# A change to a kernel

A Trainium2 kernel in Tile. Each change is traced through the code before it is run; then its result is given, and at the end why.

## The inputs

From the reference program:

~~~python
kernel_name = 'mk_gnn_resnorm_d1_gnn_r8_82d4e1'
~~~

The reference program's inputs, by name, type and shape:

~~~text
x: float32 [12500, 128]
src: int32 [200000]
dst: int32 [200000]
edge_attr_42: float32 [200000, 42]
edge_weight: float32 [200000]
node_vec: float32 [12500]
L0_gnn_w_rel1: float32 [10, 128, 128]
L0_gnn_root1: float32 [128, 128]
L0_gnn_b1: float32 [128]
L0_gnn_w_rel2: float32 [10, 128, 128]
L0_gnn_root2: float32 [128, 128]
L0_gnn_b2: float32 [128]
~~~

## The kernel

This version passes the check below. Parts that the changes do not touch are left out, as marked.

~~~python
from contextlib import ExitStack
import concourse.bass as bass
import concourse.tile as tile
from concourse import bass_isa, mybir
from concourse.bass import ds
from concourse.masks import make_identity
from concourse._compat import with_exitstack
F32 = mybir.dt.float32
BF16 = mybir.dt.bfloat16
I32 = mybir.dt.int32
AF = mybir.ActivationFunctionType
ALU = mybir.AluOpType
AX = mybir.AxisListType
PSUM = bass.MemoryType.PSUM
# ... lines 15 to 17 left out
P = 128
NREL = 10
EMB = 16
RS = 32
WN = 12
KW = NREL * WN
WZ = 48
WMAX = 120
SPREAD = 128
G = 16
QB = 4
# ... lines 29 to 39 left out
YB = 512
RN = 2 * YB
RW = RN + WMAX
RT = 11
# ... lines 44 to 49 left out
READY = 6
LOW = 1 << 13
TOPN = (1 << 14) - 1
OFF = 80
W = 128
# ... lines 55 to 57 left out
@with_exitstack
def rgcn_resnorm_kernel(ctx: ExitStack, tc: tile.TileContext, x, src, dst, attr, w_rel1, root1, b1,
                        w_rel2, root2, b2, out):
    nc = tc.nc
    N, C = x.shape
    E = src.shape[0]
    D = attr.shape[1]
    CE = CT * P
    NT = -(-E // P)
    NCH = -(-NT // CT)
    parts = [(t, min(QB, NT - t)) for t in range(0, NT, QB)]
    NPT = len(parts)
# ... lines 70 to 78 stand in the diff
        if k == NBLK - 1:
            return NT
        f = starts[k + 1] / N
        t = int((E * f + 5 * (E * f * (1 - f)) ** 0.5) / P) + 2
        if t >= NT:
            return NT
        return min(a + n for a, n in parts if a + n >= t)
    HALF = NT * P - E
    STEP = P * N // E
    assert STEP * E == P * N and C == P and E % GT == 0 and 0 < HALF < P and NT % CT and parts[-1][1] > 1
    assert all(s % P == 0 for s in starts)
    assert all(done_after(k) * STEP + OFF < starts[k] + RN for k in range(NBLK) if done_after(k) < NT)
    assert all(N <= starts[k] + RN for k in range(NBLK) if done_after(k) == NT)
    def finished_in(k):
        return -(-done_after(k) // QB) - 1 + BEHIND
    K0, K1 = KSEEN
    NR = (NT - QB * (finished_in(K0) + READY)) // RT
    T0 = NT - RT * NR
    ER = RT * P
    assert NR <= P and T0 <= 2 * CT and ER < 2048 and 2048 * LOW <= 1 << 24
    epochs = []
    for k in range(K0, K1 + 1):
        r = max(0, -(-(QB * (finished_in(k) + READY) - T0) // RT))
        assert r < NR and (not epochs or epochs[-1][1] < r)
        epochs.append((k, r))
    rows_of = [(k, r, (epochs + [(0, NR)])[i + 1][1]) for i, (k, r) in enumerate(epochs)]
    first_seen = {k: T0 + RT * r for k, r in epochs}
    def table_of(t):
        e = max(i for i, (_, r) in enumerate(epochs) if T0 + RT * r <= t)
        return e % 2
    groups, mean, var = [], [], []
    for k, a, b in rows_of:
        f = starts[k + 1] / N
        groups.append((a, b, min(ER, int(ER * (1 - f) + 4.25 * (ER * f * (1 - f)) ** 0.5) + 1), ER * (1 - f),
                       SIGMAS ** 2 * ER * f * (1 - f)))
        mean += [ER * (1 - f)] * (b - a)
        var += [ER * f * (1 - f)] * (b - a)
    cap_of = [cap for a, b, cap, *_ in groups for _ in range(a, b)]
    def extents(a, b, base):
        to, at = [], base
        for r in range(a, b):
            m, d = sum(mean[a:r]), (SIGMAS ** 2 * sum(var[a:r])) ** 0.5
            e, g = sum(mean[a:r + 1]), (SIGMAS ** 2 * sum(var[a:r + 1])) ** 0.5
            to.append((max(base, int(base + m - d) - 1), int(base + e + g) + 3))
        return to
    def row_width(r):
        f = 1 - starts[max(k for k, a in epochs if a <= r) + 1] / N
# ... lines 126 to 132 left out
    sections, slots, extent = [], 0, [{}, {}]
    for l, (a, last) in enumerate(((0, SPLIT), (SPLIT, NR))):
# ... lines 135 to 146 left out
        slots = -(-slots // P) * P
# ... lines 148 to 160 left out
    const = ctx.enter_context(tc.tile_pool(name="const", bufs=1))
    dram = ctx.enter_context(tc.tile_pool(name="dram", bufs=1, space=DRAM))
    fin = ctx.enter_context(tc.tile_pool(name="fin", bufs=1))
    small = ctx.enter_context(tc.tile_pool(name="small", bufs=2))
    ps_f = ctx.enter_context(tc.tile_pool(name="ps_f", bufs=2, space=PSUM))
# ... lines 166 to 173 left out
    keep = fast.enter_context(tc.tile_pool(name="keep", bufs=1))
    rows_ = fast.enter_context(tc.tile_pool(name="rows", bufs=2))
    gpool = fast.enter_context(tc.tile_pool(name="gpool", bufs=GB))
    dpool = fast.enter_context(tc.tile_pool(name="dpool", bufs=OB))
# ... lines 178 to 180 left out
    prep = first_layer.enter_context(tc.tile_pool(name="prep", bufs=1))
# ... lines 182 to 187 left out
    cc = keep.tile([P, 2, NREL, RW], F32, name="cc")
    def chunk_rows(c):
        return min(CT, NT - c * CT)
    def rows_from(to, a, c, left, n):
        p = chunk_rows(c)
        last = c == NCH - 1
# ... lines 194 to 209 left out
    def turned(t, c, shift=0):
# ... lines 211 to 213 left out
        pt = ps_f.tile([P, YB], F32, name="pf")
        nc.tensor.transpose(pt[:, :p], t[:p], ident[:p, :p])
        return pt, t0, p
    def to_edges(to, at, c):
        pt, t0, p = at
# ... lines 219 to 233 left out
    columns = const.tile([P, W], F32, name="columns")
    nc.gpsimd.iota(columns, pattern=[[1, W]], base=0, channel_multiplier=0,
                   allow_small_or_imprecise_dtypes=True)
# ... lines 237 to 245 left out
    place = const.tile([P, 1], F32, name="place")
    nc.gpsimd.iota(place, pattern=[[0, 1]], base=0, channel_multiplier=1, allow_small_or_imprecise_dtypes=True)
    low = const.tile([P, 1], F32, name="low")
    nc.gpsimd.iota(low, pattern=[[0, 1]], base=16 * (STEP * T0 - OFF), channel_multiplier=16 * STEP * RT,
                   allow_small_or_imprecise_dtypes=True)
# ... lines 251 to 253 left out
    at = [0]
# ... lines 255 to 261 left out
    identb = const.tile([P, P], BF16, name="identb")
# ... lines 263 to 276 left out
    flag_i = const.tile([1, 1], I32, name="flag_i")
    b_i = keep.tile([NCH, CT], I32, name="b_i")
# ... lines 279 to 283 left out
    def places():
        off = keep.tile([NCH, CT], F32, name="off")
        early(0, nc.vector.tensor_tensor(off, b_i, even, op=ALU.subtract))
        b_f = keep.tile([NCH, CT], F32, name="b_f")
        lows = keep.tile([NCH, CT], F32, name="lows")
        early(0, nc.vector.memset(lows, 0.0))
        for size in (YB, P):
            for k in range(NBLK - 1):
                if done_after(k) < NT and starts[k + 1] - starts[k] == size:
                    early(0, nc.vector.scalar_tensor_tensor(lows, even, STEP * done_after(k) - 0.5, lows,
                                                            op0=ALU.is_gt, op1=ALU.add))
            if size == YB:
                early(0, nc.vector.tensor_scalar(lows, lows, float(YB // P), None, op0=ALU.mult))
        early(0, nc.vector.tensor_scalar(lows, lows, float(P), None, op0=ALU.mult))
        early(0, nc.vector.tensor_scalar(b_f, off, float(OFF), -float(OFF), op0=ALU.min, op1=ALU.max))
        early(0, nc.vector.tensor_tensor(b_f, b_f, even, op=ALU.add))
        early(0, nc.vector.tensor_tensor(b_f, b_f, lows, op=ALU.max))
        early(0, nc.vector.tensor_tensor(lows, b_i, lows, op=ALU.is_lt))
        early(0, nc.vector.tensor_scalar(b_i, b_f, 0.0, float(N - 1), op0=ALU.max, op1=ALU.min))
        early(0, nc.vector.tensor_scalar(b_i, b_i, RN - 1, None, op0=ALU.bitwise_and))
        nc.vector.tensor_tensor(off, off, off, op=ALU.mult)
        nc.vector.tensor_scalar(off, off, float(OFF) ** 2 + 0.5, None, op0=ALU.is_gt)
        nc.vector.tensor_tensor(off, off, lows, op=ALU.max)
        worst = keep.tile([NCH, 1], F32, name="worst")
        nc.vector.tensor_reduce(worst, off, axis=AX.X, op=ALU.max)
        nc.vector.tensor_tensor(fl[:NCH], fl[:NCH], worst, op=ALU.max)
    seen_below = keep.tile([P, 1], F32, name="seen_below")
    rooms = keep.tile([P, 3], F32, name="rooms")
    some = keep.tile([P, 1], F32, name="some")
    def more(to, r, by):
        nc.vector.tensor_scalar(some, place, r - 0.5, float(by), op0=ALU.is_gt, op1=ALU.mult)
        nc.vector.tensor_tensor(to, to, some, op=ALU.add)
    def row_limits():
        nc.vector.memset(seen_below, float(starts[K0 + 1]))
        for i in range(3):
            nc.vector.memset(rooms[:, i:i + 1], float(groups[0][2 + i]))
        was_k, was = starts[K0 + 1], groups[0]
        for (k, r, _), now in zip(rows_of[1:], groups[1:]):
            more(seen_below, r, starts[k + 1] - was_k)
            for i in range(3):
                more(rooms[:, i:i + 1], r, now[2 + i] - was[2 + i])
# ... lines 325 to 330 stand in the diff
            nc.vector.tensor_scalar(u[:, c:c + 1], place, float(c * P), None, op0=ALU.add)
        low_of = [-(-extent[r >= SPLIT][r][1] // P) for r in range(NR - 1)]
        low_of[SPLIT - 1] = UX
        high_of = [extent[r >= SPLIT][r][0] // P for r in range(1, NR)]
        for to, first in zip(reach_of, (low_of, high_of)):
            nc.vector.memset(to, 0.0)
            for i, t in enumerate(first):
# ... lines 338 to 343 stand in the diff
        nc.vector.tensor_scalar(b, b, float(N - 1), -1.0, op0=ALU.min, op1=ALU.mult)
        nc.vector.tensor_scalar(b, b, float(TOPN), None, op0=ALU.add)
        yield 1
    wsb, rsb, bsb = [], [], []
    def weights_in():
        for l, (wr, ro, bi) in enumerate(((w_rel1, root1, b1), (w_rel2, root2, b2))):
            t = const.tile([P, NREL, C], F32, name=f"w{l}")
            later(nc.sync.dma_start(t, wr.rearrange("r d o -> d r o")))
            wsb.append(t)
            t = const.tile([P, C], F32, name=f"root{l}")
            later(nc.sync.dma_start(t, ro))
# ... lines 355 to 358 left out
    def argmax(c, ty, v, p, n, pool, ri, top):
        early(c, nc.vector.tensor_reduce(top[:p], v, axis=AX.X, op=ALU.max))
        eq = pool.tile([P, n, NREL], F32, name="eq")
        nc.vector.tensor_tensor(eq[:p], v, top[:p, :, None].to_broadcast([p, n, NREL]), op=ALU.is_equal)
        nc.vector.tensor_tensor(eq[:p], eq[:p], ri[:p, None, :].to_broadcast([p, n, NREL]), op=ALU.mult)
        nc.vector.tensor_reduce(top[:p], eq[:p], axis=AX.X, op=ALU.max)
        nc.vector.tensor_scalar(ty, top[:p], -1.0, float(NREL), op0=ALU.mult, op1=ALU.add)
# ... lines 366 to 375 left out
    def types_in(c):
        p = chunk_rows(c)
        last = c == NCH - 1
        d_i = prep.tile([P, P + L + 1], I32, name="d_i")
        if last:
# ... lines 381 to 393 left out
    def types_out(c, got):
        p = chunk_rows(c)
        last = c == NCH - 1
        n = p - 1 if last else p
        d_i, ty, _ = got
# ... lines 399 to 413 left out
    def checked(c, d_f):
        p = chunk_rows(c)
        bad = prep.tile([P, P], F32, name="bad")
        far = prep.tile([P, P], F32, name="far")
# ... lines 418 to 452 left out
            pc = ps_f.tile([P, 4, P], F32, name="pf")
# ... lines 454 to 475 left out
    def prepared(c):
# ... lines 477 to 493 left out
        at = keys_turned(c, got, d_f)
# ... lines 495 to 500 left out
        yield 1
        for d in range(1, L + 1, DB):
            eq = same(c, kh, d)
            yield 1
            pc = summed_up(c, eq, d, pc)
            yield 1
        yield LAND - 1
        held = [pc]
        del pc
        at = weights_turned(c, held)
        yield LAND
        weights_out(c, at)
    def block(k):
        n0, n = ranges[-1][k]
        return n0, n, [(t, min(P, n - t * P)) for t in range(-(-n // P))]
    def rows_dma(sb, dr, k, store):
        n0, n, _ = block(k)
        full = n // P
        pairs = []
        if full:
            pairs.append((sb[:, :full], dr[n0:n0 + full * P, :].rearrange("(t p) c -> p t c", p=P)))
        if n % P:
            pairs.append((sb[:n % P, full], dr[n0 + full * P:n0 + n, :]))
        for a, b in pairs:
            nc.sync.dma_start(b, a) if store else nc.sync.dma_start(a, b)
    zero = const.tile([P, YB], F32, name="zero")
    def rows_in(k):
        last = "e" if k == len(ranges[-1]) - 1 else ""
        xb = fin.tile([P, len(block(k)[2]) if last else 4, C], F32, name="xb" + last)
        rows_dma(xb, x, k, False)
        return xb
    def features_in(k, l, xb):
        n0, n, subs = block(k)
        last = "e" if k == len(ranges[-1]) - 1 else ""
        fT = fin.tile([P, (len(subs) if last else 4) * P], F32, name="fT" + last)
        if l:
            nc.sync.dma_start(fT[:, :n], hT[:, n0:n0 + n])
            return fT
        pt = ps_f.tile([P, YB], F32, name="pf")
        for t, h in subs:
            nc.tensor.transpose(pt[:, t * P:t * P + h], xb[:h, t, :], ident[:h, :h])
        nc.scalar.activation(fT[:, :n], pt[:, :n], AF.Copy)
        return fT
    def summed(fT, k, l):
        n0, n, subs = block(k)
        po = ps_f.tile([P, YB], F32, name="pf")
        nc.tensor.matmul(po[:, :n], rsb[l], fT[:, :n], start=True, stop=False)
        nc.tensor.matmul(po[:, :n], ident, acc[:, n0:n0 + n], start=False, stop=True)
# ... lines 549 to 555 stand in the diff
        n0, n, subs = block(k)
        pr = ps_f.tile([P, 4, C], F32, name="pf")
        for t, h in subs:
            nc.tensor.transpose(pr[:h, t, :], a[:, t * P:t * P + h], ident)
        if not l:
            nc.sync.dma_start(hT[:, n0:n0 + n], a[:, :n])
            hb = fin.tile([P, 4, C], F32, name="hb")
            for p, s in spans(k):
                nc.scalar.activation(hb[:p, s], pr[:p, s], AF.Copy)
            rows_dma(hb, hD, k, True)
        return pr
    def spans(k):
        n = block(k)[1]
        return [(p, slice(a, b)) for p, a, b in ((P, 0, n // P), (n % P, n // P, -(-n // P))) if p and b > a]
    def normed(k, xb, pr):
        v = fin.tile([P, 4, C], F32, name="v")
        mv = small.tile([P, 4, 2], F32, name="mv")
        rstd = small.tile([P, 4], F32, name="rstd")
        _, n, subs = block(k)
# ... lines 575 to 583 left out
        o = fin.tile([P, 4, C], F32, name="o")
        for t, h in subs:
            nc.vector.tensor_scalar(o[:h, t, :], v[:h, t, :], mv[:h, t, 0:1], rstd[:h, t:t + 1],
                                    op0=ALU.subtract, op1=ALU.mult)
        rows_dma(o, out, k, True)
    HELD = "clamped to a node on the chip"
    def cleared(l, k, h):
        n0, n, _ = block(k)
        o = n0 % RN
        H = NREL // 2
        nc.scalar.activation(cc[:, l, h * H:(h + 1) * H, o:o + n], zero[:, None, :n].to_broadcast([P, H, n]), AF.Copy)
    def folded(ls, k, w):
        if block(k)[0] % RN or not k:
            return
        s, e = cc[:, ls, :, :w], cc[:, ls, :, RN:RN + w]
        nc.vector.tensor_tensor(s, s, e, op=ALU.add)
        nc.vector.memset(e, 0.0)
    def projected(k, l, last, po=None, more=True, ring=None):
        n0, n, _ = block(k)
        o = n0 % RN
        if po is None:
            po = ps_f.tile([P, YB], F32, name="pf")
# ... lines 606 to 611 stand in the diff
    def stored(hb, b, k):
        rows_dma(hb, XH[b][:, C:], k, True)
    def gathered(g, j, table, idx, n):
        nc.gpsimd.indirect_dma_start(out=g[:, j * C:(j + n) * C], out_offset=None, in_=table,
                                     in_offset=bass.IndirectOffsetOnAxis(ap=idx, axis=0))
    def weighted(oh, j, m, w):
        s = oh[:, j * m:(j + 1) * m]
        nc.scalar.activation(s, s, AF.Copy, scale=w)
    def ones(keys, cols, n, w):
        oh = dpool.tile([P, YB], F32, name="oh")
        m = NREL * w
        o = oh[:, :n * m]
        if w == WN:
            nc.vector.tensor_tensor(o.rearrange("p (t m) -> p t m", m=m), cols[:, None, :m].to_broadcast([P, n, m]),
                                    keys[:, :, None].to_broadcast([P, n, m]), op=ALU.is_equal)
        else:
            nc.vector.tensor_tensor(o.rearrange("p (t r n) -> p t r n", r=NREL, n=w),
                                    cols[:, None, :, :w].to_broadcast([P, n, NREL, w]),
                                    keys[:, :, None, None].to_broadcast([P, n, NREL, w]), op=ALU.is_equal)
        return oh
    def offsets(row, t0, n, limits):
        lims = [limits(t0 + j) for j in range(n)]
        lims = [(lo % RN, hi % RN) if lo // RN == hi // RN else (0, RN - 1) for lo, hi in lims]
        vals = nc.values_load_multi_w_load_instructions(
            row, engines=[DVE], min_val=min(a for a, _ in lims), max_val=max(b for _, b in lims),
            skip_runtime_bounds_check_because="clamped to these nodes on the chip")[1]
        return [nc.s_assert_within(v, a, b, skip_runtime_bounds_check_because="clamped to these nodes on the chip")
                for v, (a, b) in zip(vals, lims)]
    def sum_into(ls, zp, at, off, w, shift=0):
        m = NREL * w
        if ls.stop - ls.start == 2:
            s = cc[:, :, :, ds(off, w)]
            z = zp[:, at:at + 2 * m].rearrange("c (l r n) -> c l r n", r=NREL, n=w)
        else:
            s = cc[:, ls.start, :, shift:][:, :, ds(off, w)]
            z = zp[:, at:at + m].rearrange("c (r n) -> c r n", n=w)
        nc.vector.tensor_tensor(s, s, z, op=ALU.add)
    class Later:
        def __init__(self):
            self.due = []
        def at(self, t, f):
            self.due.append((t, f))
        def run(self, t):
            while True:
                now = [d for d in self.due if d[0] <= t]
                if not now:
                    return
                for d in now:
                    self.due.remove(d)
                    d[1](t)
        def job(self, t, g, unit):
            def step(t):
                wait = next(g, None)
                if wait is not None:
                    self.at(t + wait * unit, step)
            self.at(t, step)
    ALL, ONE, TWO = slice(0, 2), slice(0, 1), slice(1, 2)
    END = 1 << 30
    def table_rows(b, a):
        n = min(2 * YB, N - a)
        h = n // P * P
        nc.scalar.dma_start(XH[b][a:a + n, :C], x[a:a + n, :])
        if h:
            nc.scalar.dma_start(XH[b][a:a + h, C:].rearrange("(t p) c -> p t c", p=P),
                                zero[:, None, :C].to_broadcast([P, h // P, C]))
        if n - h:
            nc.scalar.dma_start(XH[b][a + h:a + n, C:], zero[:n - h, :C])
    def layer_1():
        todo = Later()
        done = 0
        zps, ohs, xbs, fTs = {}, {}, {}, {}
# ... lines 683 to 689 stand in the diff
            u = QB if t < NT else 0
            folded(ALL, k, WN)
            po = [projected(k, 0, (rsb[0], fTs[k]))]
            both = starts[k + 1] > bounds(T0)[0] if k + 1 < NBLK else True
            reused = starts[k] + RN < N
            assert not reused or t + 7 * u <= (starts[k] + RN - OFF - WN) // STEP
            def rows_out(_):
                a = po.pop()
                a = fin_a.setdefault(k, shifted(a, k, 0))
                pr = ps_f.tile([P, 4, C], F32, name="pf")
                n0, n, subs = block(k)
                for i, h in subs:
                    nc.tensor.transpose(pr[:h, i, :], a[:, i * P:i * P + h], ident)
                po.append(pr)
            def rows_kept(_):
                pr = po.pop()
                hb = fin.tile([P, 4, C], F32, name="hb")
                for p, s in spans(k):
                    nc.scalar.activation(hb[:p, s], pr[:p, s], AF.Copy)
                rows_dma(hb, hD, k, True)
                if k <= K1:
                    first = 0 if k <= K0 else (k - K0) % 2
                    stored(hb, first, k)
                    if k < K1:
                        assert k <= K0 or t >= first_seen[k - 1]
                        when = t + 8 * QB if k < K0 else first_seen[k] + 2 * QB
                        todo_late.append((when, lambda t: stored(hb, 1 - first, k)))
            def second(_):
                po.append(projected(k, 1, (rsb[1], fin_a.pop(k)), more=both))
            def second_kept(_):
                n0, n, _ = block(k)
                p2 = po.pop()
                t2 = fin.tile([P, YB], F32, name="v")
# ... lines 723 to 734 stand in the diff
            if k + 1 < NBLK - 1:
                def fetch(t):
                    xbs[k + 1] = rows_in(k + 1)
                def turn(t):
                    n0, n, subs = block(k + 1)
                    pt = ps_f.tile([P, YB], F32, name="pf")
                    for i, h in subs:
                        nc.tensor.transpose(pt[:, i * P:i * P + h], xbs[k + 1][:h, i, :], ident[:h, :h])
                    po.append(pt)
                def turned_kept(t):
                    n0, n, subs = block(k + 1)
                    pt = po.pop()
                    fTs[k + 1] = fin.tile([P, 4 * P], F32, name="fT")
                    nc.scalar.activation(fTs[k + 1][:, :n], pt[:, :n], AF.Copy)
                todo.at(t + u, fetch)
                todo.at(t + 5 * u, turn)
                todo.at(t + 6 * u, turned_kept)
        fin_a = {}
        todo_late = []
        xbs[0] = rows_in(0)
        fTs[0] = features_in(0, 0, xbs[0])
        jobs = Later()
        for c in range(1, NCH):
            jobs.job(max(0, (c - 1) * CP - 3) * QB, prepared(c), QB)
# ... lines 759 to 765 stand in the diff
                nc.scalar.activation(cc[:, 1].rearrange("p r n -> p (r n)")[:, a:a + m], zero[:, :m], AF.Copy)
            jobs.at((2 + i) * QB, wipe)
        for p in range(-AHEAD, NPT + BEHIND):
            if p + AHEAD < NPT:
                t0, n = parts[p + AHEAD]
                ohs[p + AHEAD] = ones(keyE[:, t0:t0 + n], iotaP, n, WN)
            if 0 <= p + AHEAD - 1 < NPT:
                t0, n = parts[p + AHEAD - 1]
                for j in reversed(range(n)):
                    weighted(ohs[p + AHEAD - 1], j, KW, wE[:, t0 + j:t0 + j + 1])
            if p < 0:
                continue
            t = p * QB
            if p < NPT:
# ... lines 780 to 784 left out
                slot = [p % 2 * QB + j if plain else 2 * j for j in range(n)]
# ... lines 786 to 792 left out
                zps[p] = [ps_z.tile([P, YB], F32, name="zp") for _ in range(0, n, 2)]
                for j in range(n):
                    i = t0 + j
                    zp, a = zps[p][j // 2], j % 2 * 2 * KW
                    for l in (0, 1) if i >= T0 else (0,):
                        nc.tensor.matmul(zp[:, a + l * KW:a + (l + 1) * KW], g[:, (slot[j] + l) * C:(slot[j] + l + 1) * C],
                                         oh[:, j * KW:(j + 1) * KW], start=True, stop=True)
            if p == NPT - CP // 4:
                xbs[NBLK - 1] = rows_in(NBLK - 1)
                fTs[NBLK - 1] = features_in(NBLK - 1, 0, xbs[NBLK - 1])
            jobs.run(t)
            q = p - BEHIND
            if q >= 0:
                t0, n = parts[q]
                if t0 % CT == 0:
                    row = rows_.tile([1, CT], I32, name="row")
# ... lines 809 to 812 left out
                for j in range(n):
                    i = t0 + j
                    sum_into(ALL if i >= T0 else ONE, zps[q][j // 2], j % 2 * 2 * KW, offs[i % G], WN)
                del zps[q]
                while done < NBLK and t0 + n >= done_after(done):
                    finish(done, t)
                    done += 1
            todo.run(t)
# ... lines 821 to 823 left out
        todo.run(END)
        assert not todo_late and not jobs.due
    if NCH > 1:
        sources(1)
    nc.vector.memset(zero, 0.0)
    nc.sync.dma_start(CN[:, E:], zero[:1, :HALF])
    flat = cc[:, 0].rearrange("p r n -> p (r n)")
    for a in range(0, NREL * RW, YB):
        m = min(NREL * RW - a, YB)
        nc.scalar.activation(flat[:, a:a + m], zero[:, :m], AF.Copy)
# ... lines 834 to 846 left out
    weights_in()
    with tc.manual_schedule():
        layer_1()
    first_layer.close()
    comp = fast.enter_context(tc.tile_pool(name="comp", bufs=1))
    ps_m = fast.enter_context(tc.tile_pool(name="ps_m", bufs=1, space=PSUM))
    ps_y = fast.enter_context(tc.tile_pool(name="ps_y", bufs=3, space=PSUM))
    idxB = comp.tile([P, NT2], I32, name="idxB")
    keyB = comp.tile([P, NT2], F32, name="keyB")
    wB = comp.tile([P, NT2], F32, name="wB")
    rowB = comp.tile([1, NT2], I32, name="rowB")
# ... lines 858 to 878 stand in the diff
            whole = NR - 1 if to is Si else NR
            for r, n in ((0, NR // 16 * 16), (NR // 16 * 16, whole - NR // 16 * 16)):
                nc.sync.dma_start(to[r:r + n], bass.AP(a.tensor, a.offset + o + (T0 + r * RT) * P, [[ER, n], [1, ER]]))
            if whole < NR:
# ... lines 883 to 921 stand in the diff
        nc.vector.tensor_tensor(f[:NR, 1:2], f[:NR, 1:2], f[:NR, 2:3], op=ALU.is_gt)
        nc.vector.tensor_tensor(fl[:NR], fl[:NR], f[:NR, 1:2], op=ALU.max)
        nc.vector.tensor_tensor(f[:NR, 2:3], f[:NR, 0:1], rooms[:NR, 0:1], op=ALU.is_gt)
        nc.vector.tensor_tensor(fl[:NR], fl[:NR], f[:NR, 2:3], op=ALU.max)
        start = comp.tile([P, 4], I32, name="start")
        nc.vector.tensor_tensor(start[:NR, 0:1], po[:NR, 0:1], first_of[:NR], op=ALU.add)
        nc.vector.tensor_scalar(start[:NR, 1:2], start[:NR, 0:1], P - 1, None, op0=ALU.bitwise_and)
# ... lines 929 to 962 stand in the diff
        both = bass.AP(A.tensor, A.offset, [A.ap[0], [far, 2], [1, EW]])
        def put(i, c):
            u0, u1 = c * P, min(NT2, c * P + P) - 1
# ... lines 966 to 972 stand in the diff
                                    qc[:NR, :m, None].to_broadcast([NR, m, P]), op=ALU.is_equal)
            pp = ps_f.tile([P, YB], F32, name="pf")
            for j in range(m):
                nc.tensor.matmul(pp[:p, :2 * P], hot[:, j, :p], both[:, :, j * P:(j + 1) * P], start=(j == 0), stop=(j == m - 1))
            nc.scalar.activation(packed[:p, c], pp[:p, :2 * P], AF.Copy)
        put(0, first[0])
        yield 1
        head = listed(first[0])
        for i, c in enumerate(first[1:]):
            put(i + 1, c)
            next(head, None)
            yield 1
        for _ in head:
            yield 1
        ready.add(first[0])
        for a in range(0, NREL * RW, YB):
            m = min(NREL * RW - a, YB)
            nc.scalar.activation(flat[:, a:a + m], zero[:, :m], AF.Copy)
            if a // YB % 8 == 7:
                yield 1
        ready.add("ring")
        for c in first[1:]:
            yield from listed(c)
            ready.add(c)
    def listed(c):
# ... lines 998 to 1000 left out
        li = comp.tile([P, P], I32, name="li")
        s_f = comp.tile([P, P], F32, name="bs_f")
        nc.vector.tensor_copy(li[:p], la[:p])
        si = comp.tile([P, P], I32, name="si")
        nc.vector.tensor_scalar(si[:p], li[:p], 7, None, op0=ALU.arith_shift_right)
        nc.vector.tensor_scalar(s_f[:p], si[:p], float(N - 1), None, op0=ALU.min)
        ps = ps_f.tile([P, YB], F32, name="pf")
        nc.tensor.transpose(ps[:, :p], s_f[:p], ident[:p, :p])
        ki = comp.tile([P, P], I32, name="ki")
        dn = comp.tile([P, P], F32, name="dn")
        nc.vector.tensor_copy(ki[:p], lk[:p])
        nc.vector.tensor_scalar(si[:p], ki[:p], 4, None, op0=ALU.arith_shift_right)
        b = comp.tile([P, 4], F32, name="bB")
        bi = comp.tile([P, 1], I32, name="biB")
        def by_tile(to, vals):
            nc.vector.memset(to, float(vals[0]))
            for i in range(1, p):
                if vals[i] != vals[i - 1]:
                    nc.vector.tensor_scalar(b[:, 3:4], place, i - 0.5, float(vals[i] - vals[i - 1]), op0=ALU.is_gt, op1=ALU.mult)
                    nc.vector.tensor_tensor(to, to, b[:, 3:4], op=ALU.add)
# ... lines 1021 to 1033 left out
        pk = ps_f.tile([P, YB], F32, name="pf")
# ... lines 1035 to 1049 left out
        pw = ps_f.tile([P, YB], F32, name="pf")
# ... lines 1051 to 1054 left out
    def flagged():
        pf = ps_f.tile([P, YB], F32, name="pf")
# ... lines 1057 to 1060 left out
    def layer_2():
# ... lines 1062 to 1099 left out
        for l, second, t0, n, w, c, _ in bunches:
            issued.append(issued[-1] + (0 if c else n))
        NG = issued[-1]
        def reach(b):
            _, second, t0, n, _, _, w = b
            r = [(bounds2 if second else bounds)(t) for t in range(t0, t0 + n)]
            return min(lo for lo, _ in r), max(hi for _, hi in r) + w
        reaches = [reach(b) for b in bunches]
        edge = STEP * (T0 + RT * SPLIT)
        shared = edge - OFF, edge + OFF + WN
        x_last = STEP * RT * (SPLIT - 1) + STEP * T0 - OFF
        laps = x_last // RN * RN
        ends = [list(range(0, 4 * RN, YB)) + list(range(4 * RN, laps, YB // 2)) + [laps, laps + (x_last - laps) // 2, x_last, shared[1]],
                [shared[0], shared[1]] + list(range(-(-shared[1] // RN) * RN, 11 * RN + YB, YB // 2)) + list(range(11 * RN + YB, N, YB)) + [N]]
        ranges.append([])
        walk_of, clear = [], []
        for l in range(2):
            for a, b in zip(ends[l], ends[l][1:]):
                assert 0 < b - a <= YB and a // RN == (b - 1) // RN
                ranges[-1].append((a, b - a))
                walk_of.append(l)
                clear.append(a + RN < (shared[1], N)[l] + WMAX)
# ... lines 1122 to 1124 left out
        assert ranges[-1][final][0] + ranges[-1][final][1] == shared[1]
        def done_at(k):
            n0, n = ranges[-1][k]
            return 1 + max(p for p, b in enumerate(bunches) if b[0] == walk_of[k] and (reaches[p][0] < n0 + n))
        def free_until(k):
            n0 = ranges[-1][k][0]
            p = next((p for p, b in enumerate(bunches) if b[0] == walk_of[k] and reaches[p][1] > n0 + RN), NB)
            return issued[p]
        todo, jobs = Later(), Later()
        xbs, fTs = {}, {}
        turn_of = [[k for k in range(NB2) if walk_of[k] == l] for l in range(2)]
        def fetched(k):
            if k in fTs:
                return
            n0, n, subs = block(k)
            tail = "e" if walk_of[k] or k == final else ""
            if k != partial:
                assert k != final or partial in ended
                xbs[k] = (comp if tail else fin).tile([P, 4, C], F32, name="xb" + tail)
                rows_dma(xbs[k], x, k, False)
            fTs[k] = (comp if tail else fin).tile([P, 4 * P], F32, name="fT" + tail)
            nc.sync.dma_start(fTs[k][:, :n], T2[:, n0:n0 + n])
        def finish(k, i):
            todo.run(END)
            fetched(k)
# ... lines 1150 to 1157 stand in the diff
            else:
                following = following[following.index(k) + 1:][:1]
            if k == NB2 - 1:
                following = [final]
            elif following == [final]:
                following = []
            def turn(_):
                a = fin.tile([P, YB], F32, name="a")
                nc.scalar.activation(a[:, :n], po.pop()[:, :n], AF.Copy)
                if k == partial:
                    nc.sync.dma_start(T2[:, n0:n0 + n], a[:, :n])
                    fetched(following[0])
                    return
                pr = ps_f.tile([P, 4, C], F32, name="pf")
                for b, h in subs:
                    nc.tensor.transpose(pr[:h, b, :], a[:, b * P:b * P + h], ident)
                po.append(pr)
            def norm(_):
                normed(k, xbs[k], po.pop())
                if following:
                    fetched(following[0])
            by = free_until(k) if clear[k] else END
            assert i < by, (k, i, by)
            todo.at(min(i + 6 * u, by), turn)
            if clear[k]:
                todo.at(min(i + 8 * u, by), lambda i: cleared(ring, k, 0))
                todo.at(min(i + 12 * u, by), lambda i: cleared(ring, k, 1))
            if k != partial:
                todo.at(i + 10 * u, norm)
        fetched(0)
        fetched(partial)
        due = sorted((done_at(k), k) for k in range(NB2))
        ended = set()
# ... lines 1191 to 1197 stand in the diff
        jobs.job(0, brought_together(ready, wanted), QB)
        made = 0
        for p in range(-AH, NB + BE):
            if p + AH < NB:
                l, second, t0, n, w, c, _ = bunches[p + AH]
                keys = keyB if second else keyE
                assert not second or {t0 // P, (t0 + n - 1) // P} <= ready
                ohs[p + AH] = ones(keys[:, t0:t0 + n], tables[(c, WZ) if second else WN], n, w)
            if 0 <= p + AH - 1 < NB:
                l, second, t0, n, w, c, _ = bunches[p + AH - 1]
                for j in reversed(range(n)):
                    weighted(ohs[p + AH - 1], j, NREL * w, (wB if second else wE)[:, t0 + j:t0 + j + 1])
            if p == -AH:
                jobs.run(0)
            if p < 0:
                continue
            if p < NB:
                l, second, t0, n, w, c, whole = bunches[p]
                oh = ohs.pop(p)
                zp = zps[p] = ps_y.tile([P, YB], F32, name="zp")
                if not c:
                    for j in range(n):
                        if made % GQ == 0:
                            g = gpool.tile([P, GQ * C], F32, name="g")
                        gs[second, t0 + j] = g, made % GQ
                        made += 1
                        idx = (idxB if second else idxE)[:, t0 + j:t0 + j + 1]
                        gathered(g, gs[second, t0 + j][1], hD, idx, 1)
                m = NREL * w
                for j in range(n):
                    gt, b = gs[second, t0 + j]
                    nc.tensor.matmul(zp[:, j * m:(j + 1) * m], gt[:, b * C:(b + 1) * C], oh[:, j * m:(j + 1) * m],
                                     start=True, stop=True)
                    if c + w == whole:
                        del gs[second, t0 + j], gt
                i = issued[p + 1]
            if flag is None and i >= NG - 8 * QB:
                flagged()
                flag = 0
            jobs.run(i)
            q = p - BE
            if q >= 0:
                l, second, t0, n, w, c, whole = bunches[q]
                assert not l or "ring" in ready
                for j in range(n):
                    t = t0 + j
                    if (second, t) not in offs:
# ... lines 1245 to 1256 left out
                    ring = 1 - l
# ... lines 1258 to 1275 left out
    gps = ctx.enter_context(tc.tile_pool(name="gps", bufs=1, space=PSUM))
# ... lines 1277 to 1328 left out
        oh = gp.tile([P, W], BF16, name="gohb")
        nc.vector.tensor_scalar(oh, iota, d, None, op0=ALU.is_equal)
# ... lines 1331 to 1333 left out
    def g_before(table):
        def before(e, ty):
            rel = relations(ty, F32)
            pt = gps.tile([P, P], F32, name="gpt")
# ... lines 1338 to 1360 left out
    def g_messages(l):
        def messages(st):
            _, v, g, ty = st
# ... lines 1364 to 1366 left out
            for r in range(NREL):
# ... lines 1368 to 1371 left out
                pt = gps.tile([P, P], F32, name="gpt")
# ... lines 1373 to 1381 left out
        oh = gp.tile([P, W], F32, name="gohf")
        nc.vector.tensor_scalar(oh, iota, d, None, op0=ALU.is_equal)
        pc = gps.tile([P, W], F32, name="gpc")
        nc.tensor.matmul(pc, ms, oh, start=True, stop=True)
# ... lines 1386 to 1419 left out
~~~

## The check

Each version is built for the chip and then run in the instruction-level simulator with its race detector on. The run must end, and the outputs must be finite and agree with the reference within bounds. A version can fail by a data race, a semaphore race, a deadlock, NaN or inf, wrong values, a read of memory that it has not written, or a refusal by the build. The simulator fills memory that was never written with NaN and refuses most reads of bytes that still belong to an earlier tile. Tile gives a tile its slot at its first write; tiles of one tag take their slots in the order in which the code first writes them, while other ready work may be reordered; a deadlock over slots is found when the kernel is built.

## Change 1, to the kernel above

~~~diff
--- before.py
+++ after.py
@@ -70,9 +70,9 @@
     CP = CT // QB
     NPAD = N + W
     starts = list(range(0, N - YB - 2 * P, YB))
-    starts += list(range(starts[-1] + YB, N - P, P))
+    starts += list(range(starts[-1] + YB, N, P))
     lap = N // RN * RN
-    assert starts[-1] == lap
+    assert lap in starts
     NBLK = len(starts)
     ranges = [[(a, b - a) for a, b in zip(starts, starts[1:] + [N])]]
     def done_after(k):
@@ -325,6 +325,8 @@
             was_k, was = starts[k + 1], now
     NC2 = -(-NT2 // P)
     reach_of = [keep.tile([P, NC2], F32, name=f"reach{i}") for i in range(2)]
+    first_of = keep.tile([P, 1], F32, name="first_of")
+    high = keep.tile([P, 1], F32, name="high")
     def tile_limits():
         u = keep.tile([P, NC2], F32, name="u")
         for c in range(NC2):
@@ -338,6 +340,12 @@
                 nc.vector.scalar_tensor_tensor(to, u, t - 0.5, to, op0=ALU.is_gt, op1=ALU.add)
                 if i % 8 == 7:
                     yield 1
+        nc.vector.memset(first_of, 0.0)
+        was = 0
+        for r, to in sections[1:]:
+            more(first_of, r, to - was)
+            was = to
+        nc.vector.tensor_scalar(high, low, -1.0, float(16 * TOPN + 15), op0=ALU.mult, op1=ALU.add)
         a, b = reach_of
         nc.vector.tensor_scalar(a, a, -float(STEP * RT), float(TOPN - (STEP * T0 - OFF)), op0=ALU.mult, op1=ALU.add)
         nc.vector.tensor_scalar(b, b, float(STEP * RT), float(STEP * (T0 + RT) + OFF + WN), op0=ALU.mult, op1=ALU.add)
@@ -549,7 +557,8 @@
         return shifted(po, k, l)
     def shifted(po, k, l):
         n = block(k)[1]
-        a = fin.tile([P, YB], F32, name="a")
+        last = k == NBLK - 1
+        a = fin.tile([P, P if last else YB], F32, name="ae" if last else "a")
         nc.scalar.activation(a[:, :n], po[:, :n], AF.Identity if l else AF.Relu, bias=bsb[l])
         return a
     def block_rows(a, k, l):
@@ -606,6 +615,8 @@
         for r in range(NREL if more else 0):
             nc.tensor.matmul(po[:, :n], wsb[l][:, r, :], cc[:, l if ring is None else ring, r, o:o + n],
                              start=(r == 0), stop=False)
+            if ring is not None and o == 0 and k:
+                nc.tensor.matmul(po[:, :WMAX], wsb[l][:, r, :], cc[:, ring, r, RN:], start=False, stop=False)
         w, f = last
         nc.tensor.matmul(po[:, :n], w, f[:, :n], start=not more, stop=True)
         return po
@@ -683,7 +694,8 @@
         offs, row = None, None
         big = [k for k in range(NBLK) if block(k)[1] == YB]
         def finish(k, t):
-            todo.run(END)
+            if k < NBLK - 1:
+                todo.run(END)
             if k not in fTs:
                 xbs[k] = rows_in(k)
                 fTs[k] = features_in(k, 0, xbs[k])
@@ -723,12 +735,18 @@
                 nc.scalar.activation(t2[:, :n], p2[:, :n], AF.Identity, bias=bsb[1])
                 nc.sync.dma_start(T2[:, n0:n0 + n], t2[:, :n])
             todo.at(t + u, rows_out)
-            todo.at(t + 2 * u, rows_kept)
+            todo.at(t + (1 if k == NBLK - 2 else 2) * u, rows_kept)
             if reused:
                 todo.at(t + 2 * u, lambda t: cleared(0, k, 0))
                 todo.at(t + 3 * u, lambda t: cleared(0, k, 1))
-            todo.at(t + (2 if k == NBLK - 2 else 3) * u, second)
-            todo.at(t + 5 * u, second_kept)
+            if k < NBLK - 1:
+                todo.at(t + (9 if k == NBLK - 2 else 3) * u, second)
+                todo.at(t + (9 if k == NBLK - 2 else 5) * u, second_kept)
+            else:
+                todo.run(t)
+                todo.run(END)
+                todo.at(t, second)
+                todo.at(t, second_kept)
             if both:
                 todo.at(t + 6 * u, lambda t: cleared(1, k, 0))
                 todo.at(t + 7 * u, lambda t: cleared(1, k, 1))
@@ -759,7 +777,8 @@
         jobs.job(8 * QB, tile_limits(), 2 * QB)
         for b in range(2):
             for i, a in enumerate(range(0, N, 2 * YB)):
-                jobs.at((1 + (i + b * 13) * 2) * QB, lambda t, b=b, a=a: table_rows(b, a))
+                n = i + b * 13
+                jobs.at((1 + n * 3 // 2 if n < 22 else 1 + n * 2) * QB, lambda t, b=b, a=a: table_rows(b, a))
         for i, a in enumerate(range(0, NREL * RW, YB)):
             def wipe(t, a=a):
                 m = min(YB, NREL * RW - a)
@@ -858,21 +877,23 @@
     spread = comp.tile([P, NREL], F32, name="spread")
     nc.vector.tensor_scalar(spread, columns[:, :NREL], float(SPREAD), None, op0=ALU.mult)
     mask = ps_m.tile([P, 3 * YB], I32, name="go")
-    iotaM = mask[:, ER:ER + KW].bitcast(F32)
+    iotaM = mask[:, P + ER - KW:P + ER].bitcast(F32)
     nc.vector.tensor_copy(iotaM, columns[:, :KW])
     tables = {WN: iotaM}
     packed = comp.tile([P, -(-NT2 // P), 2 * P], F32, name="packed")
     def brought_together(ready, first):
-        PADS = 1024
         EW = P + ER
         spans_ = {}
         at = 0
-        for name, m in (("A", EW), ("X", PADS + ER), ("Y", PADS + ER), ("K", ER), ("S", ER), ("V", ER)):
+        for name, m in (("A", EW), ("X", EW), ("Y", EW), ("K", ER), ("S", ER), ("V", ER), ("Z", P)):
             spans_[name] = flat[:NR, at:at + m]
             at += m
-        assert 3 * ER >= 2 * EW and PADS + ER >= EW
-        A, X, Y, K, S, V = (spans_[n] for n in "AXYKSV")
+        A, X, Y, K, S, V, Z = (spans_[n] for n in "AXYKSVZ")
         Si = S.bitcast(I32)
+        skip = flat[:NR, at:at + ER // 2].bitcast(BF16)
+        turn = flat[:, at + ER // 2:at + ER].bitcast(BF16)
+        below = flat[:, EW + P:EW + P + ER // 2].bitcast(BF16)
+        at += ER
         real = E - (NT - RT) * P
         nc.vector.memset(Si[:, real:], -1)
         for to, a, o in ((Si, src, 0), (A[:, P:], CN, 0), (K, KD, L)):
@@ -883,39 +904,48 @@
                 nc.sync.dma_start(to[whole:NR, :real], bass.AP(a.tensor, a.offset + o + (NT - RT) * P, [[ER, 1], [1, real]]))
         tri, wide = flat[:, at:at + P], flat[:, at + P:at + P + NREL * WZ].rearrange("p (r n) -> p r n", n=WZ)
         assert at + P + NREL * WZ <= NREL * RW
+        yield 1
         nc.vector.tensor_tensor(wide, spread[:, :, None].to_broadcast([P, NREL, WZ]),
                                 columns[:, None, :WZ].to_broadcast([P, NREL, WZ]), op=ALU.add)
+        nc.vector.memset(below, 1.0)
+        nc.vector.tensor_scalar(below[:, :P], columns, place, None, op0=ALU.is_ge)
         nc.vector.tensor_scalar(tri, columns, place, None, op0=ALU.is_gt)
-        for c in range(0, WMAX, WZ):
-            w = min(WZ, WMAX - c)
-            t = mask[:, c * NREL:(c + w) * NREL].bitcast(F32).rearrange("p (r n) -> p r n", n=w)
-            nc.vector.tensor_scalar(t, wide[:, :, :w], float(c), None, op0=ALU.add)
-            tables[c, WZ] = t
-        assert WMAX * NREL <= ER
-        first_of = comp.tile([P, 1], F32, name="first_of")
-        nc.vector.memset(first_of, 0.0)
-        was = 0
-        for r, to in sections[1:]:
+        for r, _ in sections[1:]:
             nc.vector.memset(tri[:r, r:], 0.0)
-            more(first_of, r, to - was)
-            was = to
-        high = comp.tile([P, 1], F32, name="high")
-        nc.vector.tensor_scalar(high, low, -1.0, float(16 * TOPN + 15), op0=ALU.mult, op1=ALU.add)
-        yield 2
+        yield 1
         nc.scalar.activation(A[:, :P], zero[:NR, :P], AF.Copy)
-        for t in (X, Y):
-            for a in range(0, PADS, YB):
-                nc.scalar.activation(t[:, a:a + YB], zero[:NR], AF.Copy)
-        nc.vector.tensor_scalar(V, Si, seen_below[:NR], None, op0=ALU.is_ge)
+        nc.scalar.activation(X[:, :P], zero[:NR, :P], AF.Copy)
+        nc.scalar.activation(Y[:, :P], zero[:NR, :P], AF.Copy)
+        none = iotaM[:NR, 0:1].to_broadcast([NR, ER])
+        nc.vector.scalar_tensor_tensor(skip, Si, seen_below[:NR], none, op0=ALU.is_lt, op1=ALU.add)
+        for a in range(0, RT, 4):
+            pt = ps_f.tile([P, YB], F32, name="pf")
+            n = min(RT - a, 4)
+            for j in range(n):
+                nc.tensor.matmul(pt[:, j * P:j * P + NR], skip[:, (a + j) * P:(a + j + 1) * P], identb[:NR, :NR],
+                                 start=True, stop=True)
+            for j in range(n):
+                nc.scalar.activation(turn[:, (a + j) * P:(a + j) * P + NR], pt[:, j * P:j * P + NR], AF.Copy)
+        nc.vector.scalar_tensor_tensor(V, Si, seen_below[:NR], none, op0=ALU.is_ge, op1=ALU.add)
+        yield 1
+        before = mask[:NR, :ER].bitcast(F32)
+        for j in range(RT):
+            for a in range(0, ER, YB):
+                lo, hi = max(a, j * P), min(a + YB, ER)
+                if lo < hi:
+                    nc.tensor.matmul(before[:, lo:hi], turn[:, j * P:j * P + NR], below[:, lo - j * P:hi - j * P],
+                                     start=(j == 0), stop=((j + 1) * P >= hi))
+            if j in (1, 4):
+                yield 1
+        nc.vector.scalar_tensor_tensor(A[:, P:], Si, 128.0, A[:, P:], op0=ALU.mult, op1=ALU.add)
+        nc.vector.scalar_tensor_tensor(K, K, low[:NR], none, op0=ALU.subtract, op1=ALU.max)
         f = comp.tile([P, 4], F32, name="fB")
-        nc.vector.tensor_reduce(f[:NR, 0:1], V, axis=AX.X, op=ALU.add)
+        nc.vector.tensor_scalar(f[:NR, 0:1], before[:, ER - 1:], -1.0, float(ER), op0=ALU.mult, op1=ALU.add)
         nc.vector.tensor_tensor(f[:NR, 1:2], f[:NR, 0:1], rooms[:NR, 1:2], op=ALU.subtract)
         nc.vector.tensor_copy(f[:NR, 2:3], rooms[:NR, 2:3])
         po = ps_f.tile([P, YB], F32, name="pf")
         nc.tensor.matmul(po[:NR, :3], tri[:NR, :NR], f[:NR, :3], start=True, stop=True)
-        nc.vector.scalar_tensor_tensor(A[:, P:], Si, 128.0, A[:, P:], op0=ALU.mult, op1=ALU.add)
-        nc.vector.tensor_scalar(X[:, PADS:], V, -1.0, 1.0, op0=ALU.mult, op1=ALU.add)
-        nc.vector.tensor_scalar(K, K, low[:NR], 0.0, op0=ALU.subtract, op1=ALU.max)
+        nc.vector.scalar_tensor_tensor(before, before, float(LOW), K, op0=ALU.mult, op1=ALU.add)
         yield 1
         nc.vector.tensor_tensor(f[:NR, 1:3], f[:NR, 1:3], po[:NR, 1:3], op=ALU.add)
         nc.vector.tensor_tensor(f[:NR, 1:2], f[:NR, 1:2], f[:NR, 1:2], op=ALU.mult)
@@ -929,34 +959,45 @@
         nc.vector.tensor_scalar(start[:NR, 2:3], start[:NR, 0:1], 7, None, op0=ALU.arith_shift_right)
         nc.vector.tensor_scalar(f[:NR, 2:3], start[:NR, 1:2], -float(LOW), float(P * LOW), op0=ALU.mult, op1=ALU.add)
         nc.vector.tensor_copy(f[:NR, 3:4], start[:NR, 2:3])
-        nc.vector.tensor_scalar(K, K, f[:NR, 2:3], None, op0=ALU.add)
-        a, b = X, Y
+        d0, d1 = X.bitcast(I32), Y.bitcast(I32)
+        nc.vector.scalar_tensor_tensor(d0[:, P:], before, f[:NR, 2:3], V, op0=ALU.add, op1=ALU.mult)
+        yield 1
+        go, gl = mask[:NR, :EW - KW], Z.bitcast(I32)
+        assert 64 < KW < P
         for s in range(11):
             m = 1 << s
-            nc.vector.tensor_tensor(b[:, PADS:], a[:, PADS:], a[:, PADS - m:PADS + ER - m], op=ALU.add)
-            a, b = b, a
-            if s % 3 == 2:
-                yield 1
-        nc.vector.scalar_tensor_tensor(b[:, PADS:], a[:, PADS:], float(LOW), K, op0=ALU.mult, op1=ALU.add)
-        d0, d1 = a[:, PADS - P:].bitcast(I32), b[:, PADS - P:].bitcast(I32)
-        nc.vector.tensor_tensor(d0[:, P:], b[:, PADS:], V, op=ALU.mult)
-        yield 1
-        far = EW + 2 * (PADS + ER)
-        Q_, go = flat[:NR, far:far + EW], flat[:NR, far + EW:far + 2 * EW].bitcast(I32)
-        for s in range(11):
-            m = 1 << s
-            nc.vector.tensor_scalar(go, d0, LOW << s, None, op0=ALU.bitwise_and)
-            nc.vector.scalar_tensor_tensor(d1, go, 0.5, d0, op0=ALU.is_lt, op1=ALU.mult)
+            l = P - m
+            near = s < 7 and l < KW
+            nc.vector.tensor_scalar(go, d0[:, KW:], LOW << s, None, op0=ALU.bitwise_and)
+            if near:
+                nc.vector.tensor_scalar(gl[:, l:KW], d0[:, l:KW], LOW << s, None, op0=ALU.bitwise_and)
+                nc.vector.scalar_tensor_tensor(d1[:, l:KW], gl[:, l:KW], 0.5, d0[:, l:KW], op0=ALU.is_lt, op1=ALU.mult)
+            elif s >= 7:
+                nc.vector.tensor_copy(d1[:, :KW], d0[:, :KW])
+            nc.vector.scalar_tensor_tensor(d1[:, KW:], go, 0.5, d0[:, KW:], op0=ALU.is_lt, op1=ALU.mult)
             yield 1
-            nc.vector.copy_predicated(d1[:, :EW - m], go[:, m:], d0[:, m:])
-            nc.vector.copy_predicated(A[:, :EW - m], go[:, m:], A[:, m:])
+            c = max(m, KW)
+            for to, a in ((d1, d0), (A, A)):
+                if near:
+                    nc.vector.copy_predicated(to[:, l - m:KW - m], gl[:, l:KW], a[:, l:KW])
+                nc.vector.copy_predicated(to[:, c - m:EW - m], go[:, c - KW:], a[:, c:])
             d0, d1 = d1, d0
             yield 1
-        nc.vector.tensor_scalar(d1, d0, LOW - 1, None, op0=ALU.bitwise_and)
-        nc.vector.tensor_scalar(Q_, d1, -1.0, high[:NR], op0=ALU.mult, op1=ALU.add)
-        nc.vector.scalar_tensor_tensor(Q_, d0, 0.5, Q_, op0=ALU.is_gt, op1=ALU.mult)
+        far = 3 * EW
+        v = flat[:NR, far:far + EW]
+        for a, b, t in ((0, KW, gl[:, :KW]), (KW, EW, go)):
+            q = t.bitcast(F32)
+            nc.vector.tensor_scalar(t, d0[:, a:b], LOW - 1, None, op0=ALU.bitwise_and)
+            nc.vector.tensor_scalar(q, t, -1.0, high[:NR], op0=ALU.mult, op1=ALU.add)
+            nc.vector.scalar_tensor_tensor(v[:, a:b], d0[:, a:b], 0.5, q, op0=ALU.is_gt, op1=ALU.mult)
         nc.vector.scalar_tensor_tensor(A, d0, 0.5, A, op0=ALU.is_gt, op1=ALU.mult)
         yield 1
+        for c in range(0, WMAX, WZ):
+            w = min(WZ, WMAX - c)
+            t = mask[:, c * NREL:(c + w) * NREL].bitcast(F32).rearrange("p (r n) -> p r n", n=w)
+            nc.vector.tensor_scalar(t, wide[:, :, :w], float(c), None, op0=ALU.add)
+            tables[c, WZ] = t
+        assert WMAX * NREL <= ER
         n = -(-NT2 // P)
         assert sorted(first) == list(range(n))
         hots = [t[:, :EW].rearrange("r (c t) -> r c t", t=P) for t in (X, Y)]
@@ -966,7 +1007,9 @@
             p = u1 + 1 - u0
             m = max(-(-(P - 1 + cap_of[r]) // P) for r in range(rows_at(u0, extent[u0 >= UX])[0], rows_at(u1, extent[u1 >= UX])[1] + 1))
             assert m * P <= EW
-            qc = comp.tile([P, EW // P], F32, name="qc")
+            o = WMAX * NREL + i * (EW // P)
+            assert o + EW // P <= EW - KW
+            qc = mask[:, o:o + EW // P].bitcast(F32)
             nc.vector.tensor_scalar(qc[:NR, :m], columns[:NR, :m], f[:NR, 3:4], -float(u0), op0=ALU.add, op1=ALU.add)
             hot = hots[i % 2]
             nc.vector.tensor_tensor(hot[:, :m], columns[:NR, None, :].to_broadcast([NR, m, P]),
@@ -1150,8 +1193,9 @@
             ring = 1 - walk_of[k]
             n0, n, subs = block(k)
             u = (1 if n > YB * 5 // 8 else 0.7) if i < NG else 0
-            folded(slice(ring, ring + 1), k, WMAX)
             po = [projected(k, 1, (ident, fTs[k]), ring=ring)]
+            if n0 % RN == 0 and k:
+                nc.scalar.activation(cc[:, ring, :, RN:], zero[:, None, :WMAX].to_broadcast([P, NREL, WMAX]), AF.Copy)
             following = turn_of[walk_of[k]]
             if k == partial:
                 following = turn_of[1][1:2]
@@ -1191,7 +1235,7 @@
         busy = 0
         flag = None
         gs, ohs, zps, offs = {}, {}, {}, {}
-        AH, BE = 3, 2
+        AH, BE = 4, 2
         i = 0
         ready = set()
         wanted = list(dict.fromkeys(c for _, second, t0, n, *_ in bunches if second for c in (t0 // P, (t0 + n - 1) // P)))
~~~

### Trace

1. Hunks in order.
 - `starts` runs to N in steps of P, and the assert becomes `lap in starts`: one more block.
 - `first_of` and `high` move from `comp` to `keep` and are filled in `tile_limits`.
 - `shifted` gets tag "ae", width P, for k == NBLK-1.
 - `projected` adds matmuls on `cc[:, ring, r, RN:]` into `po`.
 - Layer 1 `finish`: no flush at the top for the last block; `second` is re-timed.
 - `table_rows` is issued earlier.
 - `brought_together`: `iotaM` moves to the end of `mask`; X and Y shrink to EW; the prefix sum moves to TensorE in PSUM; `go` moves to PSUM; `Z` is added; tables and `qc` go into `mask` late.
 - Layer 2 `finish`: `folded` gives way to a ScalarE zeroing.
 - `AH` goes from 3 to 4.

2. Blocks. The old assert gives N - lap in (P, 2P]. `b * 13` table pieces suggest 12 full laps, so take lap = 12288 and, for scale only, N = 12500. Starts then end 12160, 12288, 12416, with NBLK = 29 and a last block of 84. `rows_dma` takes only the `n % P` branch (`sb[:84, 0]`). `spans` drops the empty full part. `xbe` is [P,1,C] and `fTe` is P wide, enough for 84. `places` loops over `range(NBLK - 1)` and so adds the new boundary as a step of size P, so edges that arrive late still raise the flag. `folded` now acts at block 27 (12288 % 1024 = 0) and returns at 28 (offset 128). Closed.

3. Is ring 1 cleared before `second` reads it? For k = NBLK-2, `second` sits at t+9u while `cleared(1, k, 0)` sits at t+6u. With E = 200000 (STEP 8, NT 1563), done_after(27) = 1556, two parts before the end. `finish(28)` therefore comes at t+8, before t+24, and calls `todo.run(END)`. `run` walks `now` in insertion order, and `second`, `second_kept` were inserted before both `cleared`. With u = 0 the same insertion order holds. Six parts would be needed to invert it, and the last block holds well under 1% of the edges plus a margin of tiles. Closed under this scale.

4. Last block order. In `finish(28)`, t >= NT gives u = 0, so `todo.run(t)` runs `rows_out` and `rows_kept` of 28; then END runs the rest of 27; then 28's `second` and `second_kept` are appended ahead of its `cleared`. Does 28's activation wait on 27's "a", which stays held until `second`? The tag "ae" separates them, and n <= P fits. PSUM "pf": 28's `po` and then `pr` are consumed before 27's `second` allocates, so two slots serve. `po` is a list local to each call. Closed.

5. `first_of` and `high`: written in `tile_limits` during layer 1 by `more(first_of, ...)` and from `low`, an early const. The job starts at 8*QB, and layer 1 asserts `not jobs.due`. Both are written before layer 2 reads them. Closed.

6. Scratch sizes: ER = 1408, EW = 1536. A, X, Y take 4608; K, S, V end at 8832; Z ends at 8960; `skip` and `turn` end at 10368; `tri` and `wide` end at 10976. `flat` holds 10*1144 = 11440. `below` is 704 words at X[:, P:832], dead before `d0[:, P:]` is written. `X[:, :P]` is zeroed separately and is disjoint from it. Closed.

7. PSUM `mask`, 1536 words, three banks. `before` is 0..1407, `go` 0..1415, `iotaM` 1416..1535. Does a start matmul in bank 2 destroy `iotaM`? The Trainium skill's PSUM page says `first_mm` clears bits over the bank, not data, and those columns are not written. Chain: j=0 writes 0-512, 512-1024, 1024-1408 with start; j=1 writes 128-512 and the rest without; j=3 closes bank 0 at hi=512, j=7 bank 1, j=10 bank 2. At j=4 bank 0 has lo=512, hi=512 and is skipped. `below[p, c]` is c >= p for 128 columns, then 1, so the sum is an inclusive count of `skip`. Each `turn` block is filled in columns :NR, the only ones read. Operands are bf16 on both sides, the values 0 and 1 are exact, and accumulation is fp32. Closed.

8. Operand legality. The PSUM page says VectorE may take one PSUM tensor input. `skip` and `V`: Si in SBUF, `none` in PSUM. K: `none` only. `before*LOW+K`: one. `d0`: `before` only. `copy_predicated`: `go` only. `v`: q only. `hot`: `qc` only. PSUM outputs are all 4-byte. No GpSimd or DMA operand touches `mask`. Closed.

9. Arithmetic. `none` is column 0 of the iota, zero. f0 = ER - last prefix equals the old sum of V. d0 = (count*LOW + K + f2)*V is the old expression, bounded by the 2^24 assert.

10. Split compaction, KW = 120. Data starts at column 128. After s=0..2 the minimum is 121, so skipping columns under 120 loses nothing. s=3 moves down to 113. s=4: l=112, `gl[112:120]` goes to 96:104, and the main copy starts at 120 to 104. s=5 has l=96 against minimum 97; s=6 has l=64 against minimum 65. Are stale columns left in the ping-pong? X[:P] and Y[:P] start at zero; X's data from 113 is overwritten from 96 at s=5, and Y's from 96 is overwritten from 64 at s=6; s>=7 copies `[:KW]` whole. A is shifted low part first, so no source is lost. `v` at 3*EW covers dead K and 128 words of dead S, and `both` uses that `far`. Closed.

11. Late tables fill 0..1199 after `go` is dead; `qc` starts at 1200 and is asserted below 1416. `ones` reads `tables[(c, WZ)]` only for second-table bunches, after `ready` holds the chunk, hence after this step. Yield counts are about equal (30 before, 30 after); the `<= ready` assert, one bunch earlier with AH = 4, depends on omitted constants.

12. `projected` overhang: `po[:, :120]` is added after the r=0 start in the same bank; where a bit is set it adds. This equals the old fold if n >= 120. Blocks at a ring start are 256 or 512 wide, and the last (lap to N) is above 128; the block at `laps` depends on SPLIT, which is not printed. The zeroing follows the matmuls in code and touches the same bytes, so it is ordered.

13. AH = 4: oh tiles p..p+4 are live together, five slots of `dpool`. `OB` is left out; with four slots the build would find a cycle. The printed lines do not settle it.

14. Ranking: no fault is established. Residual risks are the five live `oh` tiles (build deadlock), then a narrow block at `laps`. The riskiest new access is `before` sharing bank 2 with `iotaM`, closed by `first_mm` clearing bits and not data. The forecast is a pass.

Verdict before the run: it passes the check (chance of passing: 77 in 100).

### Result

The version passed the check. It also gave the right result on a Trainium2 chip.

## Why change 1 passed

A near version deadlocked:

~~~text
DeadlockException: Deadlock detected!
Tile a_19527 (needed by I-19528, InstActivation from kernel.py::561) is waiting for a slot of tag 'a' (without tag= or offset=, a tile's tag is its name) of pool 'fin' (bufs=1); all of that tag's slots are held by a_19505.
Tile oh_19714 (needed by I-19715, InstTensorTensor from kernel.py::635) is waiting for a slot of tag 'oh' (without tag= or offset=, a tile's tag is its name) of pool 'dpool' (bufs=6); all of that tag's slots are held by oh_19599, oh_19609, oh_19615, oh_19621, oh_19627, oh_19661.
If the tiles on a line above must be live at the same time, raise bufs= for their tag or give some of them another tag.
[cut]
~~~

From that version to this one:

~~~diff
--- before.py
+++ after.py
@@ -558,5 +558,6 @@
     def shifted(po, k, l):
         n = block(k)[1]
-        a = fin.tile([P, YB], F32, name="a")
+        last = k == NBLK - 1
+        a = fin.tile([P, P if last else YB], F32, name="ae" if last else "a")
         nc.scalar.activation(a[:, :n], po[:, :n], AF.Identity if l else AF.Relu, bias=bsb[l])
         return a
~~~

It most easily breaks at the last two blocks of layer 1. The block NBLK - 2 makes `a` in `rows_out` and keeps it in `fin_a` until `second`, now set for `t + 9 * u`. With no flush at the top of `finish` for the last block, `todo.run(t)` runs the last block's `rows_out` first. The older `second` follows only in the next `todo.run(END)`.

Pool `fin` has `bufs=1`. In the near version both blocks use tag `a`: I-19528 writes a_19527 and waits on the slot of a_19505. Likely, the last block's transposes, which need a_19527, stand on TensorE ahead of the older block's `second` matmul. That matmul is what would free a_19505, so the cycle closes. The message names the tag and its holder, not these matmuls.

The `oh` line, with all six slots held, is likely the same stop seen further on: TensorE never consumes those tiles.

The passing version gives the last block tag `ae`, P columns wide, which suffices because the last block has at most P nodes. Its write therefore waits for no slot of `a`. The two versions differ in that alone. The rule comes from the message (one slot, both tiles live) and from the printed `bufs=1`.

The trace in hindsight. No step that the verdict rests on is false. Step 4 decided it: it asked whether the last block waits on the older "a" and closed on the tag "ae", which is exactly what the near version lacks. Step 14 still ranked `before` beside `iotaM` as the riskiest access; the near run points to the slot of `a` instead. Step 13 rested on the left-out `OB`; the message prints `bufs=6` for `dpool`, so the five live `oh` tiles fit. Its claim that four slots would give a cycle does not follow from the printed lines: `ones` for bunch p + 4 would only wait on VectorE for the matmuls of bunch p, which do not need that tile. Steps 2 and 3 assumed N and E. Step 11 left open whether chunks are ready in time with `AH = 4`, and step 12 the width of the block at `laps`; the pass settles both for this input.

To carry over. When a change under `manual_schedule` postpones the last read of a tile in a pool with `bufs=1`, run the deferred jobs in order and check whether a later tile of the same tag is first written before that read, and whether that read stands on its engine behind work that needs the later tile; if so, give the later tile its own tag or another slot, or run the read first.
